# A change to a kernel

A Trainium2 kernel in Tile. Each change is traced through the code before it is run; then its result is given, and at the end why.

## The reference

~~~python
import numpy as np
import jax
import jax.numpy as jnp
def _softmax(x, axis=-1):
    return jax.nn.softmax(x, axis=axis)
def _gelu(x):
    return jax.nn.gelu(x, approximate=True)
def _silu(x):
    return jax.nn.silu(x)
def _sigmoid(x):
    return jax.nn.sigmoid(x)
def _layernorm(x, axis=-1, eps=1e-5):
    m = jnp.mean(x, axis=axis, keepdims=True)
    v = jnp.var(x, axis=axis, keepdims=True)
    return (x - m) / jnp.sqrt(v + eps)
def _scatter_add(tgt, idx, src, axis=0):
    return tgt.at[idx].add(src)
def _segment_sum(src, seg, n):
    return jax.ops.segment_sum(src, seg, n)
kernel_name = 'mk_conv_preact_d1_conv_nchw256_345500'
def setup_inputs(seed: int = 0):
    np.random.seed(seed)
    _w = jnp.asarray
    def _rec_inputs():
        import jax
        import jax.numpy as jnp
        _gk = jax.random.key(seed)
        x = -0.0005153 + 1.001 * jax.random.normal(jax.random.fold_in(_gk, 1), (16, 256, 28, 28), jnp.float32)
        return x
    x = _rec_inputs()
    def _L0_conv_setup():
        import jax, jax.numpy as jnp
        import numpy as np
        EPS = 1e-05
        def amm_conv3x3(x, centroids, w_sub, stride=1):
            B = x.shape[0]
            C, k, s = centroids.shape
            patches = jax.lax.conv_general_dilated_patches(x, (3, 3), (stride, stride), 'SAME')
            Ho, Wo = (patches.shape[2], patches.shape[3])
            p = patches.reshape(B, C, s, Ho * Wo).transpose(0, 3, 1, 2)
            d = jnp.sum(p * p, axis=-1)[..., None] - 2.0 * jnp.einsum('bncs,cks->bnck', p, centroids) + jnp.sum(centroids * centroids, axis=-1)[None, None]
            attn = jax.nn.softmax(-d, axis=-1)
            lut = jnp.einsum('cks,cso->cko', centroids, w_sub)
            out = jnp.einsum('bnck,cko->bno', attn, lut)
            return out.transpose(0, 2, 1).reshape(B, -1, Ho, Wo)
        def bn_inference(x, gamma, beta, mean, var):
            inv = gamma * jax.lax.rsqrt(var + EPS)
            return x * inv[None, :, None, None] + (beta - mean * inv)[None, :, None, None]
        def se_layer(x, w1, b1, w2, b2):
            s = jnp.mean(x, axis=(2, 3))
            s = jax.nn.relu(s @ w1 + b1)
            s = jax.nn.sigmoid(s @ w2 + b2)
            return x * s[:, :, None, None]
        key = jax.random.key(seed)
        ks = jax.random.split(key, 8)
        B, C, H, W = (16, 256, 28, 28)
        k, s, red = (16, 9, 16)
        return {'x': jax.random.normal(ks[0], (B, C, H, W), jnp.float32), 'centroids1': jax.random.normal(ks[1], (C, k, s), jnp.float32), 'wsub1': jax.random.normal(ks[2], (C, s, C), jnp.float32) * 0.05, 'bn1_gamma': jnp.ones((C,), jnp.float32), 'bn1_beta': jnp.zeros((C,), jnp.float32), 'bn1_mean': jax.random.normal(ks[3], (C,), jnp.float32), 'bn1_var': jax.random.uniform(ks[4], (C,), jnp.float32), 'centroids2': jax.random.normal(ks[5], (C, k, s), jnp.float32), 'wsub2': jax.random.normal(ks[6], (C, s, C), jnp.float32) * 0.05, 'bn2_gamma': jnp.ones((C,), jnp.float32), 'bn2_beta': jnp.zeros((C,), jnp.float32), 'bn2_mean': jax.random.normal(jax.random.fold_in(key, 10), (C,), jnp.float32), 'bn2_var': jax.random.uniform(jax.random.fold_in(key, 11), (C,), jnp.float32), 'se_w1': jax.random.normal(ks[7], (C, C // red), jnp.float32) * 0.1, 'se_b1': jnp.zeros((C // red,), jnp.float32), 'se_w2': jax.random.normal(jax.random.fold_in(key, 12), (C // red, C), jnp.float32) * 0.1, 'se_b2': jnp.zeros((C,), jnp.float32)}
    _L0_conv_all = _L0_conv_setup()
    _L0_conv_in = {k: v for k, v in _L0_conv_all.items() if k in ('centroids1', 'wsub1', 'bn1_gamma', 'bn1_beta', 'bn1_mean', 'bn1_var', 'centroids2', 'wsub2', 'bn2_gamma', 'bn2_beta', 'bn2_mean', 'bn2_var', 'se_w1', 'se_b1', 'se_w2', 'se_b2', )}
    del _L0_conv_all
    return {
        "x": x,
        "L0_conv_centroids1": _L0_conv_in["centroids1"],
        "L0_conv_wsub1": _L0_conv_in["wsub1"],
        "L0_conv_bn1_gamma": _L0_conv_in["bn1_gamma"],
        "L0_conv_bn1_beta": _L0_conv_in["bn1_beta"],
        "L0_conv_bn1_mean": _L0_conv_in["bn1_mean"],
        "L0_conv_bn1_var": _L0_conv_in["bn1_var"],
        "L0_conv_centroids2": _L0_conv_in["centroids2"],
        "L0_conv_wsub2": _L0_conv_in["wsub2"],
        "L0_conv_bn2_gamma": _L0_conv_in["bn2_gamma"],
        "L0_conv_bn2_beta": _L0_conv_in["bn2_beta"],
        "L0_conv_bn2_mean": _L0_conv_in["bn2_mean"],
        "L0_conv_bn2_var": _L0_conv_in["bn2_var"],
        "L0_conv_se_w1": _L0_conv_in["se_w1"],
        "L0_conv_se_b1": _L0_conv_in["se_b1"],
        "L0_conv_se_w2": _L0_conv_in["se_w2"],
        "L0_conv_se_b2": _L0_conv_in["se_b2"],
    }
def reference(x, L0_conv_centroids1, L0_conv_wsub1, L0_conv_bn1_gamma, L0_conv_bn1_beta, L0_conv_bn1_mean, L0_conv_bn1_var, L0_conv_centroids2, L0_conv_wsub2, L0_conv_bn2_gamma, L0_conv_bn2_beta, L0_conv_bn2_mean, L0_conv_bn2_var, L0_conv_se_w1, L0_conv_se_b1, L0_conv_se_w2, L0_conv_se_b2):
    import jax
    import jax.numpy as jnp
    def _L0_conv_ref(x, centroids1, wsub1, bn1_gamma, bn1_beta, bn1_mean, bn1_var, centroids2, wsub2, bn2_gamma, bn2_beta, bn2_mean, bn2_var, se_w1, se_b1, se_w2, se_b2):
        import jax, jax.numpy as jnp
        import numpy as np
        EPS = 1e-05
        def amm_conv3x3(x, centroids, w_sub, stride=1):
            B = x.shape[0]
            C, k, s = centroids.shape
            patches = jax.lax.conv_general_dilated_patches(x, (3, 3), (stride, stride), 'SAME')
            Ho, Wo = (patches.shape[2], patches.shape[3])
            p = patches.reshape(B, C, s, Ho * Wo).transpose(0, 3, 1, 2)
            d = jnp.sum(p * p, axis=-1)[..., None] - 2.0 * jnp.einsum('bncs,cks->bnck', p, centroids) + jnp.sum(centroids * centroids, axis=-1)[None, None]
            attn = jax.nn.softmax(-d, axis=-1)
            lut = jnp.einsum('cks,cso->cko', centroids, w_sub)
            out = jnp.einsum('bnck,cko->bno', attn, lut)
            return out.transpose(0, 2, 1).reshape(B, -1, Ho, Wo)
        def bn_inference(x, gamma, beta, mean, var):
            inv = gamma * jax.lax.rsqrt(var + EPS)
            return x * inv[None, :, None, None] + (beta - mean * inv)[None, :, None, None]
        def se_layer(x, w1, b1, w2, b2):
            s = jnp.mean(x, axis=(2, 3))
            s = jax.nn.relu(s @ w1 + b1)
            s = jax.nn.sigmoid(s @ w2 + b2)
            return x * s[:, :, None, None]
        out = amm_conv3x3(x, centroids1, wsub1, stride=1)
        out = jax.nn.relu(bn_inference(out, bn1_gamma, bn1_beta, bn1_mean, bn1_var))
        out = amm_conv3x3(out, centroids2, wsub2, stride=1)
        out = bn_inference(out, bn2_gamma, bn2_beta, bn2_mean, bn2_var)
        out = se_layer(out, se_w1, se_b1, se_w2, se_b2)
        return jax.nn.relu(out + x)
    def _gn(v, G=32, eps=1e-5):
        B_, C_, H_, W_ = v.shape
        g = v.reshape(B_, G, C_ // G, H_, W_)
        m = jnp.mean(g, axis=(2, 3, 4), keepdims=True)
        s = jnp.var(g, axis=(2, 3, 4), keepdims=True)
        return ((g - m) / jnp.sqrt(s + eps)).reshape(v.shape)
    def _ln_c(v, eps=1e-6):
        m = jnp.mean(v, axis=1, keepdims=True)
        s = jnp.var(v, axis=1, keepdims=True)
        return (v - m) / jnp.sqrt(s + eps)
    def _ln_t(v, eps=1e-5):
        m = jnp.mean(v, axis=-1, keepdims=True)
        s = jnp.var(v, axis=-1, keepdims=True)
        return (v - m) / jnp.sqrt(s + eps)
    def _to_tokens(v):
        B_, C_, H_, W_ = v.shape
        return v.reshape(B_, C_, H_ * W_).transpose(0, 2, 1)
    def _from_tokens(t, like):
        B_, C_, H_, W_ = like.shape
        return t.transpose(0, 2, 1).reshape(B_, C_, H_, W_)
    x = x + _L0_conv_ref(_gn(x), L0_conv_centroids1, L0_conv_wsub1, L0_conv_bn1_gamma, L0_conv_bn1_beta, L0_conv_bn1_mean, L0_conv_bn1_var, L0_conv_centroids2, L0_conv_wsub2, L0_conv_bn2_gamma, L0_conv_bn2_beta, L0_conv_bn2_mean, L0_conv_bn2_var, L0_conv_se_w1, L0_conv_se_b1, L0_conv_se_w2, L0_conv_se_b2)
    return x
~~~

## The kernel

This version passes the check below. Lines that stand in the diff are not repeated here, as marked.

~~~python
from contextlib import ExitStack
# ... lines 2 to 105 stand in the diff
        nc.vector.tensor_mul(sc, sc, ga)
# ... lines 107 to 158 stand in the diff
        for k in range(NB):
            for i in range(2):
                nc.vector.bn_stats(st[:, k, i, :], xs[b][:, k, i * (HW // 2) : (i + 1) * (HW // 2)])
            nc.vector.bn_aggr(mv[:, k, :], st[:, k])
# ... lines 163 to 201 stand in the diff
                nc.tensor.matmul(
                    ps[0:RED], lhsT=w1_sb[:, k, :], rhs=ysum[:, k, i : i + 1],
                    start=(n == 0), stop=(n == 2 * NB - 1),
                )
                n += 1
        hid = small.tile([RED, 1], F32, name="se_hid")
        nc.scalar.activation(hid, ps[0:RED], AF.Relu, bias=b1_sb, scale=1.0 / HW)
# ... lines 209 to 219 stand in the diff
            nc.scalar.activation(
                gt[:, k : k + 1], ps[:, k : k + 1], AF.Exp, bias=nb2_sb[:, k : k + 1], scale=-1.0
# ... lines 222 to 403 stand in the diff
~~~

## The check

Each version is built for the chip and then run in the instruction-level simulator with its race detector on. The run must end, and the outputs must be finite and agree with the reference within bounds. A version can fail by a data race, a semaphore race, a deadlock, NaN or inf, wrong values, a read of memory that it has not written, or a refusal by the build. The simulator fills memory that was never written with NaN and refuses most reads of bytes that still belong to an earlier tile. Tile gives a tile its slot at its first write; tiles of one tag take their slots in the order in which the code first writes them, while other ready work may be reordered; a deadlock over slots is found when the kernel is built. The race detector takes semaphore waits and drains, with what follows from them, as order. Queue order serves between TensorE's matmuls and transposes, except in the row-tile case below; on another engine it does not order a compute instruction's write after an earlier compute instruction's read, whatever the distance. It also counts as data races, when nothing orders them, two engines on one PSUM bank and 32-partition quadrant, reads included; two matmuls from different row tiles of one tiling mode into one bank and quadrant; and two Pool instructions in which different Q7 cores both read or both write the same 16 partitions, the cores being counted from each operand's start partition. A wait on an engine's compute instruction covers its earlier compute instructions. Most reads of SBUF or PSUM bytes last written under another tensor's name are refused, padding included.

## Change 1, to the kernel above

~~~diff
--- before.py
+++ after.py
@@ -2,104 +2,129 @@
 import concourse.bass as bass
 import concourse.tile as tile
 from concourse import mybir
-from concourse.masks import make_identity, make_block_diagonal
+from concourse.masks import make_block_diagonal
 from concourse._compat import with_exitstack
 F32 = mybir.dt.float32
 AF = mybir.ActivationFunctionType
 ALU = mybir.AluOpType
 AX = mybir.AxisListType
 PSUM = bass.MemoryType.PSUM
+DRAM = bass.MemoryType.DRAM
 P = 128
 H = W = 28
 HW = H * W
-WP = W + 2
-NPAD = WP * WP + 4
-RUN = H * WP
+NPAD = (H + 2) * W
 K = 16
-S = 9
-J = 8
-KR = 1 + J * S
-ROWS = 4
-PT = ROWS * W
-PP = ROWS * WP
-HALVES = ((0, 4), (4, 3))
-NPB = 4
+NCH = 3
+NRT = 88
+NT = NRT // 4
+NG = NT // 2
+CPAD = NRT * NCH
 GN_EPS = 1e-5
 BN_EPS = 1e-5
+PROW = [(v, 8) for v in range(7)] + [(24, 1), (27, 1)]
+ONE = 30
+MROW = (7, 15, 23)
+NROW = [r for r in range(32) if r % 8 != 7][:27]
+PXT = ((0, 384, 0, 384), (384, 400, 368, 416))
+UNITS = ((0, 2), (2, 2), (4, 2), (6, 2), (8, 2), (10, 1))
+def prow(j, s):
+    base, step = PROW[j * 3 + s % 3]
+    return base + step * (s // 3)
 @with_exitstack
 def kernel_body(
     ctx: ExitStack,
     tc: tile.TileContext,
     x: bass.AP,
-    cent1: bass.AP,
-    wsub1: bass.AP,
-    g1: bass.AP,
-    be1: bass.AP,
-    mu1: bass.AP,
-    va1: bass.AP,
-    cent2: bass.AP,
-    wsub2: bass.AP,
-    g2: bass.AP,
-    be2: bass.AP,
-    mu2: bass.AP,
-    va2: bass.AP,
+    wd1: bass.AP,
+    cw1: bass.AP,
+    ws1: bass.AP,
+    wd2: bass.AP,
+    cw2: bass.AP,
+    ws2: bass.AP,
+    nhalf: bass.AP,
+    mones: bass.AP,
+    vec: bass.AP,
     se_w1: bass.AP,
     se_b1: bass.AP,
     se_w2: bass.AP,
-    se_b2: bass.AP,
     out: bass.AP,
 ):
     nc = tc.nc
     B, C, _ = x.shape
     NB = C // P
-    NQ = C // 32
-    G = 4 * NQ
     RED = se_w1.shape[1]
-    NPAIR = 16
     const = ctx.enter_context(tc.tile_pool(name="const", bufs=1))
+    dram = ctx.enter_context(tc.tile_pool(name="dram", bufs=1, space=DRAM))
+    drot = ctx.enter_context(tc.tile_pool(name="drot", bufs=3, space=DRAM))
     small = ctx.enter_context(tc.tile_pool(name="small", bufs=3))
-    p_lg = ctx.enter_context(tc.tile_pool(name="p_lg", bufs=2, space=PSUM))
-    p_tp = ctx.enter_context(tc.tile_pool(name="p_tp", bufs=2, space=PSUM))
     p_acc = ctx.enter_context(tc.tile_pool(name="p_acc", bufs=1, space=PSUM))
-    def psum_small(n):
-        t = p_tp.tile([P, 512], F32, tag="tp", name="ps")
-        return t[:, :n]
-    ident = const.tile([P, P], F32, name="ident")
-    make_identity(nc, ident)
+    p_ring = ctx.enter_context(tc.tile_pool(name="p_ring", bufs=6, space=PSUM))
     gmat = const.tile([P, P], F32, name="gmat")
     make_block_diagonal(nc, gmat, 8)
+    ctx.enter_context(tc.manual_schedule())
+    def bank(name):
+        return p_ring.tile([P, 512], F32, tag="ps", name=name)
+    def view(t, off, dims):
+        return bass.AP(t.tensor, t.offset + off, [list(d) for d in dims])
+    DX = CPAD * NPAD
+    d_home = [dram.tile([3 * CPAD, NPAD], F32, name=f"home{i}") for i in range(2)]
+    d_pat = [dram.tile([NRT * 32, HW], F32, name=f"pat{i}") for i in range(3)]
+    d_zero = dram.tile([2, NPAD], F32, name="zero")
+    zo = const.tile([2, NPAD], F32, name="zo")
+    nc.vector.memset(zo, 1.0)
+    nc.vector.memset(zo[0:1], 0.0)
+    xpool = ctx.enter_context(tc.tile_pool(name="xpool", bufs=2))
+    def load_x(b):
+        t = xpool.tile([P, NB, HW], F32, tag="xt", name="xt")
+        nc.sync.dma_start(t, x[b].rearrange("(b p) n -> p b n", p=P))
+        xs[b] = t
+    xs = {}
+    load_x(0)
+    nc.sync.dma_start(d_zero, zo)
+    def zeros(dims):
+        return view(d_zero, 0, dims)
+    with nc.allow_non_contiguous_dma(reason="borders, once"):
+        for t in d_home:
+            nc.scalar.dma_start(view(t, 0, [[NPAD, 3 * CPAD], [29 * W, 2], [1, W]]), zeros([[0, 3 * CPAD], [0, 2], [1, W]]))
+            nc.scalar.dma_start(view(t, C * NPAD, [[DX, 3], [NPAD, CPAD - C], [1, NPAD]]), zeros([[0, 3], [0, CPAD - C], [1, NPAD]]))
+            for dx, col in ((0, 0), (2, W - 1)):
+                nc.scalar.dma_start(
+                    view(t, dx * DX + W + col, [[NPAD, CPAD], [W, H], [1, 1]]), zeros([[0, CPAD], [0, H], [1, 1]])
+                )
+    for t in d_pat:
+        nc.scalar.dma_start(view(t, 7 * HW, [[32 * HW, NRT], [8 * HW, 4], [1, HW]]), zeros([[0, NRT], [0, 4], [1, HW]]))
+        nc.scalar.dma_start(view(t, ONE * HW, [[32 * HW, NRT], [1, HW]]), view(d_zero, NPAD, [[0, NRT], [1, HW]]))
     nc.vector.tensor_scalar_mul(gmat, gmat, 1.0 / 8.0)
-    neghalf = const.tile([P, 1], F32, name="neghalf")
-    nc.vector.memset(neghalf, -0.5)
-    xn_bufs = [const.tile([P, NB, NPAD], F32, name=f"xn{i}") for i in range(3)]
-    h_bufs = [const.tile([P, NB, NPAD], F32, name=f"h{i}") for i in range(2)]
-    for t in xn_bufs + h_bufs:
-        nc.gpsimd.memset(t, 0.0)
-    pt_bufs = [const.tile([KR, NB, RUN], F32, name=f"pt{i}") for i in range(NPB)]
-    for t in pt_bufs:
-        nc.vector.memset(t[0:1], 1.0)
-    vecs = const.tile([P, 8, NB], F32, name="vecs")
+    mhalf = const.tile([P, NB], F32, name="mhalf")
+    nc.vector.memset(mhalf, -0.5)
+    def load(ap, name):
+        t = const.tile(list(ap.shape), F32, name=name)
+        nc.sync.dma_start(t, ap)
+        return t
+    vecs = load(vec, "vecs")
+    nhalf_sb = load(nhalf, "nhalf_sb")
+    mones_sb = load(mones, "mones_sb")
+    wd = [load(wd1, "wd0")]
+    cw = [load(cw1, "cw0")]
+    ws = [load(ws1, "ws0")]
+    wd.append(load(wd2, "wd1"))
+    cw.append(load(cw2, "cw1"))
+    ws.append(load(ws2, "ws1"))
     w1_sb = const.tile([P, NB, RED], F32, name="w1_sb")
+    nc.sync.dma_start(w1_sb, se_w1.rearrange("(b p) r -> p b r", p=P))
+    w2_sb = load(se_w2, "w2_sb")
     b1_sb = const.tile([RED, 1], F32, name="b1_sb")
-    w2_sb = const.tile([RED, C], F32, name="w2_sb")
+    nc.sync.dma_start(b1_sb, se_b1.rearrange("(p o) -> p o", o=1))
     nb2_sb = const.tile([P, NB], F32, name="nb2_sb")
-    with nc.allow_non_contiguous_dma(reason="per-channel vectors"):
-        for i, v in enumerate((g1, be1, mu1, va1, g2, be2, mu2, va2)):
-            nc.scalar.dma_start(vecs[:, i, :], v.rearrange("(b p) -> p b", p=P))
-        nc.scalar.dma_start(nb2_sb, se_b2.rearrange("(b p) -> p b", p=P))
-        nc.scalar.dma_start(b1_sb, se_b1.rearrange("(p o) -> p o", o=1))
-    nc.scalar.dma_start(w1_sb, se_w1.rearrange("(b p) r -> p b r", p=P))
-    nc.scalar.dma_start(w2_sb, se_w2)
-    nc.vector.tensor_scalar_mul(nb2_sb, nb2_sb, -1.0)
+    nc.vector.tensor_scalar_mul(nb2_sb, vecs[:, :, 8], -1.0)
     def rsqrt(dst, src, eps, n):
         t = small.tile([P, n], F32, name="rs_t")
         nc.gpsimd.tensor_scalar(t, src, eps, None, op0=ALU.add)
         nc.gpsimd.tensor_tensor(dst, t, mhalf[:, :n], ALU.pow)
-    mhalf = const.tile([P, NB], F32, name="mhalf")
-    nc.vector.memset(mhalf, -0.5)
     bn = []
     for l in range(2):
-        ga, be, mu, va = (vecs[:, 4 * l + i, :] for i in range(4))
+        ga, be, mu, va = (vecs[:, :, 4 * l + i] for i in range(4))
         sc = const.tile([P, NB], F32, name=f"bnsc{l}")
         sh = const.tile([P, NB], F32, name=f"bnsh{l}")
         rsqrt(sc, va, BN_EPS, NB)
@@ -107,52 +132,32 @@
         nc.vector.tensor_mul(sh, mu, sc)
         nc.vector.tensor_sub(sh, be, sh)
         bn.append((sc, sh))
-    wd = [const.tile([KR, G, P], F32, name=f"wd{l}") for l in range(2)]
-    lut = [const.tile([P, G, C], F32, name=f"lut{l}") for l in range(2)]
-    def setup_layer(l, cent, wsub, spool):
-        wdl, lutl = wd[l], lut[l]
-        nc.vector.memset(wdl, 0.0)
-        cv = cent.rearrange("(q j r) s k -> r j s q k", j=J, r=4)
-        wv = wsub.rearrange("(q j r) s o -> r s j q o", j=J, r=4)
-        for j in range(J):
-            for r in range(4):
-                nc.scalar.dma_start(
-                    wdl[1 + j : KR : J, r * NQ : (r + 1) * NQ, j * K : (j + 1) * K],
-                    cv[r, j],
-                )
-        for r in range(4):
-            ws = spool.tile([KR, NQ, C], F32, name="ws")
-            nc.gpsimd.memset(ws[0:1], 0.0)
-            for s in range(S):
-                nc.sync.dma_start(ws[1 + J * s : 1 + J * (s + 1)], wv[r, s])
-            for qi in range(NQ):
-                g = r * NQ + qi
-                ps = psum_small(C)
-                nc.tensor.matmul(ps, lhsT=wdl[:, g, :], rhs=ws[:, qi, :], start=True, stop=True)
-                nc.scalar.copy(lutl[:, g, :], ps)
-        wf = wdl.rearrange("p g m -> p (g m)")
-        for c0 in range(0, G * P, 512):
-            sq = spool.tile([KR, 512], F32, name="sq")
-            nc.vector.tensor_mul(sq, wf[:, c0 : c0 + 512], wf[:, c0 : c0 + 512])
-            ps = psum_small(512)
-            nc.tensor.matmul(ps[0:1], lhsT=neghalf[0:KR], rhs=sq, start=True, stop=True)
-            nc.scalar.copy(wf[0:1, c0 : c0 + 512], ps[0:1])
-    def inner(t, b, r0=0, nr=H):
-        v = t[:, b, 0 : WP * WP].rearrange("p (r w) -> p r w", w=WP)
-        return v[:, 1 + r0 : 1 + r0 + nr, 1 : 1 + W]
-    with tc.tile_pool(name="setup", bufs=2) as spool:
-        setup_layer(0, cent1, wsub1, spool)
-        setup_layer(1, cent2, wsub2, spool)
-    xpool = ctx.enter_context(tc.tile_pool(name="xpool", bufs=3))
-    ypool = ctx.enter_context(tc.tile_pool(name="ypool", bufs=1))
-    zpool = ctx.enter_context(tc.tile_pool(name="zpool", bufs=5))
-    apool = ctx.enter_context(tc.tile_pool(name="apool", bufs=3))
-    xs = {}
-    def load_x(b):
-        t = xpool.tile([P, NB, HW], F32, name="xt")
-        nc.sync.dma_start(t, x[b].rearrange("(b p) n -> p b n", p=P))
-        xs[b] = t
+    spool_cm = tc.tile_pool(name="setup", bufs=2)
+    def setup_codes(l, spool):
+        wf = wd[l].rearrange("p t m -> p (t m)")
+        n = NT * 64
+        for c0 in range(0, n, 512):
+            m = min(512, n - c0)
+            sq = spool.tile([P, 512], F32, name="sq")
+            nc.gpsimd.tensor_tensor(sq[:, :m], wf[:, c0 : c0 + m], wf[:, c0 : c0 + m], ALU.mult)
+            ps = bank("sqp")
+            nc.tensor.matmul(ps[:, :m], lhsT=nhalf_sb, rhs=sq[:, :m], start=True, stop=True)
+            nc.vector.tensor_add(wf[:, c0 : c0 + m], wf[:, c0 : c0 + m], ps[:, :m])
+        nc.vector.tensor_add(wd[l], wd[l], mones_sb.unsqueeze(1).to_broadcast([P, NT, 64]))
+    with spool_cm as spool:
+        setup_codes(0, spool)
+        setup_codes(1, spool)
+    hpool = ctx.enter_context(tc.tile_pool(name="hpool", bufs=1))
+    ppool = ctx.enter_context(tc.tile_pool(name="ppool", bufs=5))
+    tpool = ctx.enter_context(tc.tile_pool(name="tpool", bufs=5))
+    epool = ctx.enter_context(tc.tile_pool(name="epool", bufs=8))
+    npool = ctx.enter_context(tc.tile_pool(name="npool", bufs=4))
+    rpool = ctx.enter_context(tc.tile_pool(name="rpool", bufs=2))
+    mxs = [const.tile([P, 8, 32], F32, name=f"mx{i}") for i in range(2)]
+    for t in mxs:
+        nc.vector.memset(t, 0.0)
     gst = {}
+    nrm = {}
     def gn_stats(b):
         st = small.tile([P, NB, 2, 6], F32, name="gn_st")
         mv = small.tile([P, NB, 2], F32, name="gn_mv")
@@ -163,39 +168,61 @@
         gst[b] = mv
     def gn_mean(b):
         mv = gst[b]
-        ps = psum_small(2 * NB)
+        ps = bank("gnp")[:, : 2 * NB]
         nc.tensor.matmul(ps, lhsT=gmat, rhs=mv.rearrange("p b t -> p (b t)"), start=True, stop=True)
-        gm = small.tile([P, NB, 2], F32, name="gn_gm")
+        gm = small.tile([P, NB, 2], F32, name="gn_gm", bufs=6)
         nc.vector.tensor_copy(gm.rearrange("p b t -> p (b t)"), ps)
         dv = small.tile([P, NB], F32, name="gn_dv")
         nc.vector.tensor_sub(dv, mv[:, :, 0], gm[:, :, 0])
         nc.vector.tensor_mul(dv, dv, dv)
         gst[b] = gm, dv
     def gn_var(b):
-        gm, dv = gst[b]
-        ps = psum_small(NB)
+        gm, dv = gst.pop(b)
+        ps = bank("gnp")[:, :NB]
         nc.tensor.matmul(ps, lhsT=gmat, rhs=dv, start=True, stop=True)
         var = small.tile([P, NB], F32, name="gn_var")
         nc.vector.tensor_add(var, gm[:, :, 1], ps)
-        rstd = small.tile([P, NB], F32, name="gn_rstd")
+        rstd = small.tile([P, NB], F32, name="gn_rstd", bufs=6)
         rsqrt(rstd, var, GN_EPS, NB)
-        gst[b] = gm, rstd
+        nrm[b] = gm, rstd
+    homes = {}
     def gn_apply(b):
-        gm, rstd = gst.pop(b)
+        gm, rstd = nrm[b]
+        t = hpool.tile([P, NB, HW], F32, tag="xn", name="xn")
+        xt = xs.pop(b)
         for k in range(NB):
-            nc.vector.tensor_scalar(
-                inner(xn_bufs[b % 3], k),
-                xs[b][:, k].rearrange("p (r w) -> p r w", w=W),
-                gm[:, k, 0:1],
-                rstd[:, k : k + 1],
-                op0=ALU.subtract,
-                op1=ALU.mult,
-            )
+            nc.gpsimd.tensor_scalar(
+                t[:, k], xt[:, k], gm[:, k, 0:1], rstd[:, k : k + 1], op0=ALU.subtract, op1=ALU.mult
+            )
+        homes[0, b] = t
+    def pat_of(l, b):
+        if l == 0:
+            return d_pat[2 if b == 1 else 0]
+        return d_pat[0 if b == B - 1 else 1]
+    def to_home(l, b, part):
+        src, dst = homes[l, b], d_home[l]
+        if part == 0:
+            nc.sync.dma_start(view(dst, DX + W, [[NPAD, P], [P * NPAD, NB], [1, HW]]), src)
+            return
+        k, dx = (part - 1) // 2, 2 * ((part - 1) % 2)
+        img = src[:, k].rearrange("p (r w) -> p r w", w=W)
+        to = dx * DX + k * P * NPAD + W
+        if dx == 0:
+            nc.sync.dma_start(view(dst, to + 1, [[NPAD, P], [W, H], [1, W - 1]]), img[:, :, 0 : W - 1])
+        else:
+            nc.sync.dma_start(view(dst, to, [[NPAD, P], [W, H], [1, W - 1]]), img[:, :, 1:W])
+    def to_pat(l, b, n):
+        dx, j = n // 3, n % 3
+        base, step = PROW[j * 3 + dx]
+        nc.sync.dma_start(
+            view(pat_of(l, b), base * HW, [[32 * HW, NRT], [step * HW, 3], [1, HW]]),
+            view(d_home[l], dx * DX + j * NPAD, [[3 * NPAD, NRT], [W, 3], [1, HW]]),
+        )
     ys = {}
     se = {}
     def se_hidden(b):
         _, ysum = ys[b]
-        ps = psum_small(1)
+        ps = bank("sep")[:, :1]
         n = 0
         for k in range(NB):
             for i in range(2):
@@ -209,11 +236,10 @@
         se[b] = hid
     def se_gate(b):
         hid = se[b]
-        ps = psum_small(NB)
+        ps = bank("sep")[:, :NB]
         for k in range(NB):
             nc.tensor.matmul(
-                ps[:, k : k + 1], lhsT=w2_sb[:, k * P : (k + 1) * P], rhs=hid,
-                start=True, stop=True,
+                ps[:, k : k + 1], lhsT=w2_sb[:, k * P : (k + 1) * P], rhs=hid, start=True, stop=True
             )
         gt = small.tile([P, NB], F32, name="se_gt")
         for k in range(NB):
@@ -222,182 +248,310 @@
             )
         nc.vector.tensor_scalar_add(gt, gt, 1.0)
         nc.vector.reciprocal(gt, gt)
-        se[b] = gt
-    def finish(b):
-        gt = se.pop(b)
-        y, _ = ys.pop(b)
-        xt = xs.pop(b)
-        for k in range(NB):
-            yk = y[:, k].rearrange("p (r w) -> p r w", w=W)
-            nc.vector.scalar_tensor_tensor(
-                yk, yk, gt[:, k : k + 1], inner(xn_bufs[b % 3], k), op0=ALU.mult, op1=ALU.add
-            )
-        nc.vector.scalar_tensor_tensor(y, y, 0.0, xt, op0=ALU.max, op1=ALU.add)
-        nc.sync.dma_start(out[b].rearrange("(b p) n -> p b n", p=P), y)
-    def im2col(l, b, n):
-        q, r = n % 4, n // 4
-        src = xn_bufs[b % 3] if l == 0 else h_bufs[b % 2]
-        t = pt_bufs[im2col.count % NPB]
-        im2col.count += 1
-        for s in range(S):
-            off = (s // 3) * WP + s % 3
+        gm, rstd = nrm[b]
+        nb = small.tile([P, NB], F32, name="se_nb")
+        nc.vector.tensor_mul(nb, gm[:, :, 0], rstd)
+        nc.vector.tensor_scalar_mul(nb, nb, -1.0)
+        se[b] = gt, nb
+    def finish(b, k):
+        gt, nb = se[b]
+        y, _ = ys[b]
+        _, rstd = nrm[b]
+        xt = xs[b]
+        nc.scalar.activation(y[:, k], y[:, k], AF.Identity, bias=nb[:, k : k + 1], scale=gt[:, k : k + 1])
+        nc.vector.scalar_tensor_tensor(y[:, k], xt[:, k], rstd[:, k : k + 1], y[:, k], op0=ALU.mult, op1=ALU.add)
+        nc.vector.scalar_tensor_tensor(y[:, k], y[:, k], 0.0, xt[:, k], op0=ALU.max, op1=ALU.add)
+    def store(b):
+        nc.sync.dma_start(out[b].rearrange("(b p) n -> p b n", p=P), ys.pop(b)[0])
+        for d in (se, nrm, xs):
+            d.pop(b)
+    def patches(u):
+        g0, ng = u["span"]
+        px, n, wpx, wn = u["px"]
+        pt = ppool.tile([P, 4, 416], F32, tag="pt", name="pt")
+        nc.sync.dma_start(
+            pt[:, : 2 * ng, :wn],
+            view(pat_of(u["l"], u["b"]), 2 * g0 * P * HW + wpx, [[HW, P], [P * HW, 2 * ng], [1, wn]]),
+        )
+        u["pt"] = pt
+        u["mx"] = mxs[u["n"] % 2]
+    def logits(u, gi, first, rows, n):
+        l, g = u["l"], u["span"][0] + gi
+        bs = [bank("lg") for _ in range(4)]
+        for i in range(4):
+            for h in range(2):
+                nc.tensor.matmul(
+                    bs[i][64 * h : 64 * h + 64, :n],
+                    lhsT=wd[l][32 * i : 32 * i + rows, 2 * g + h, :],
+                    rhs=u["pt"][32 * i : 32 * i + rows, 2 * gi + h, first : first + n],
+                    start=True, stop=True,
+                )
+        return bs
+    def a_logits(u, gi):
+        u["lg", gi] = logits(u, gi, 0, 31, u["px"][3])
+    def a_turn(u, gi):
+        n = u["px"][3]
+        zs = []
+        for i in range(4):
+            z = tpool.tile([P, 416], F32, tag="z", name="z")
+            nc.vector.transpose(z[:, :n], u["lg", gi][i][:, :n])
+            zs.append(z)
+        u["z", gi] = zs
+        del u["lg", gi]
+    def a_max(u, gi):
+        n = u["px"][3]
+        for i, z in enumerate(u.pop(("z", gi))):
+            nc.vector.tensor_reduce(
+                u["mx"][:, 4 * gi + i].rearrange("p (c b) -> p b c", c=2)[:, : n // 32],
+                z[:, :n].rearrange("p (b c k) -> p b c k", c=2, k=K),
+                axis=AX.X, op=ALU.max,
+            )
+    def m_turn(u):
+        ng = u["span"][1]
+        mt = small.tile([P, 8, 32], F32, name="mt")
+        nc.vector.transpose(
+            mt[:, : 4 * ng].rearrange("p a b -> p (a b)"), u["mx"][:, : 4 * ng].rearrange("p a b -> p (a b)")
+        )
+        u["mt"] = mt
+    def m_out(u):
+        ng = u["span"][1]
+        d = drot.tile([2 * 8 * 64, 32], F32, tag="dm", name="dm")
+        for h in range(2):
             nc.sync.dma_start(
-                t[1 + J * s : 1 + J * (s + 1)],
-                src[32 * q + r : 32 * q + r + 4 * J - 3 : 4, :, off : off + RUN],
-            )
-        return t
-    im2col.count = 0
-    def logits(u):
-        l, g, pt, k, (t0, nt) = u["l"], u["g"], u["pt"], u["k"], u["half"]
-        lg = p_lg.tile([P, 512], F32, tag="lg", name="lg")
-        for i in range(nt):
-            c0 = (t0 + i) * PP
+                view(d, h * 16384, [[32, 64], [2048, 4 * ng], [1, 32]]), u["mt"][64 * h : 64 * h + 64, : 4 * ng]
+            )
+        u["dm"] = d
+    def m_in(u):
+        px, n, wpx, _ = u["px"]
+        ng = u["span"][1]
+        for h in range(2):
+            nc.sync.dma_start(
+                u["pt"][7::8, h : 2 * ng : 2, px - wpx : px - wpx + n],
+                view(u["dm"], h * 16384 + px - wpx, [[512, 16], [8192, ng], [1, n]]),
+            )
+    def b_logits(u, gi):
+        px, n, wpx, _ = u["px"]
+        u["lg", gi] = logits(u, gi, px - wpx, 31, n)
+    def b_exp(u, gi):
+        n = u["px"][1]
+        es = []
+        for bk in u.pop(("lg", gi)):
+            e = epool.tile([P, 400], F32, tag="e", name="e")
+            nc.scalar.activation(e[:, :n], bk[:, :n], AF.Exp, scale=2.0)
+            es.append(e)
+        u["e", gi] = es
+    def b_num(u, gi):
+        l, g, n = u["l"], u["span"][0] + gi, u["px"][1]
+        bs = [bank("nm") for _ in range(2)]
+        for i, e in enumerate(u.pop(("e", gi))):
+            for h in range(2):
+                nc.tensor.matmul(
+                    bs[h][32 * i : 32 * i + 32, :n],
+                    lhsT=cw[l][64 * h : 64 * h + 64, g, i, :],
+                    rhs=e[64 * h : 64 * h + 64, :n],
+                    start=True, stop=True,
+                )
+        u["nm", gi] = bs
+    def b_keep(u, gi):
+        n, ng = u["px"][1], u["span"][1]
+        if gi == 0:
+            u["q"] = npool.tile([P, 4 * 400], F32, tag="q", name="q")
+        for h, bk in enumerate(u.pop(("nm", gi))):
+            nc.scalar.copy(u["q"][:, (2 * gi + h) * n : (2 * gi + h + 1) * n], bk[:, :n])
+    def s_out(u):
+        m = 2 * u["span"][1] * u["px"][1]
+        u["ds"] = drot.tile([16, 1600], F32, tag="ds", name="ds")
+        nc.sync.dma_start(view(u["ds"], 0, [[m, 16], [1, m]]), u["q"][7::8, :m])
+    def s_in(u):
+        m = 2 * u["span"][1] * u["px"][1] // 8
+        u["sp"] = small.tile([P, 200], F32, name="sp")
+        nc.sync.dma_start(u["sp"][:, :m], view(u["ds"], 0, [[m, P], [1, m]]))
+    def r_make(u):
+        m = 2 * u["span"][1] * u["px"][1] // 8
+        sp = u["sp"][:, :m]
+        nc.scalar.activation(sp, sp, AF.Ln)
+        nc.scalar.activation(sp, sp, AF.Exp, scale=-1.0)
+    def r_out(u):
+        m = 2 * u["span"][1] * u["px"][1] // 8
+        u["dr"] = drot.tile([16, 1600], F32, tag="dr", name="dr")
+        nc.sync.dma_start(view(u["dr"], 0, [[m, P], [1, m]]), u["sp"][:, :m])
+    def r_in(u):
+        m = 2 * u["span"][1] * u["px"][1]
+        u["rt"] = rts[u["n"] % 2]
+        nc.sync.dma_start(u["rt"][7::8, :m], view(u["dr"], 0, [[m, 16], [1, m]]))
+    MASK = [31] * 32
+    for ni, r in enumerate(NROW):
+        MASK[r] = MROW[ni // 9]
+    for r in MROW:
+        MASK[r] = r
+    def c_scale(u, gi):
+        n = u["px"][1]
+        for h in range(2):
+            a = (2 * gi + h) * n
+            rb = rpool.tile([P, 400], F32, tag="rb", name="rb", bufs=3)
+            nc.vector.stream_shuffle(rb[:, :n], u["rt"][:, a : a + n], MASK)
+            nc.gpsimd.tensor_tensor(u["q"][:, a : a + n], u["q"][:, a : a + n], rb[:, :n], ALU.mult)
+    def c_look(u, gi, o):
+        l, g, n = u["l"], u["span"][0] + gi, u["px"][1]
+        key = l, u["b"], u["pi"], o
+        if g == 0:
+            accs[key] = p_acc.tile([P, 512], F32, tag=f"acc{o}", name=f"acc{o}")
+        for h in range(2):
+            a = (2 * gi + h) * n
             nc.tensor.matmul(
-                lg[:PP, i * P : (i + 1) * P], lhsT=pt[:, k, c0 : c0 + PP], rhs=wd[l][:, g, :],
-                start=True, stop=True,
-            )
-        n = nt * J
-        lv = lg[:PP, : nt * P].rearrange("p (n k) -> p n k", k=K)
-        mx = small.tile([PP, n], F32, tag="mx", name="mx")
-        nc.vector.tensor_reduce(mx, lv, axis=AX.X, op=ALU.max)
-        z = zpool.tile([PP, 4 * P], F32, name="z")
-        zv = z[:, : nt * P].rearrange("p (n k) -> p n k", k=K)
-        nc.vector.tensor_tensor(zv, lv, mx.unsqueeze(2).to_broadcast([PP, n, K]), ALU.subtract)
-        nc.scalar.activation(z[:, : nt * P], z[:, : nt * P], AF.Exp, scale=2.0)
-        u["z"], u["zv"], u["n"] = z, zv, n
-    def normalise(u):
-        zv, n = u["zv"], u["n"]
-        sm = small.tile([PP, n], F32, tag="sm", name="sm")
-        nc.vector.tensor_reduce(sm, zv, axis=AX.X, op=ALU.add)
-        nc.vector.reciprocal(sm, sm)
-        nc.gpsimd.tensor_tensor(zv, zv, sm.unsqueeze(2).to_broadcast([PP, n, K]), ALU.mult)
-    def transpose(u):
-        z, nt = u["z"], u["half"][1]
-        tp = p_tp.tile([P, 512], F32, tag="tp", name="tp")
-        for i in range(nt):
-            nc.tensor.transpose(tp[:, i * PP : (i + 1) * PP], z[:, i * P : (i + 1) * P], ident[:PP, :PP])
-        at = apool.tile([P, 4 * PT], F32, name="at")
-        nc.scalar.copy(
-            at[:, : nt * PT].rearrange("p (r w) -> p r w", w=W),
-            tp[:, : nt * PP].rearrange("p (r w) -> p r w", w=WP)[:, :, 0:W],
-        )
-        u["at"] = at
-    def lookup(u):
-        l, g, hi, nt, acc = u["l"], u["g"], u["hi"], u["half"][1], u["acc"]
-        for o in range(NB):
-            if u["first"]:
-                acc[o, hi] = p_acc.tile([P, 512], F32, tag=f"acc{o}{hi}", name=f"acc{o}{hi}")
-            nc.tensor.matmul(
-                acc[o, hi][:, : nt * PT], lhsT=lut[l][:, g, o * P : (o + 1) * P],
-                rhs=u["at"][:, : nt * PT], start=u["first"], stop=u["last"],
-            )
-        if u["last"]:
-            evacuate(u)
-    def evacuate(u):
-        l, b, hi, (t0, nt), acc = u["l"], u["b"], u["hi"], u["half"], u["acc"]
+                accs[key][:, :n], lhsT=ws[l][:, 2 * g + h, o * P : (o + 1) * P], rhs=u["q"][:, a : a + n],
+                start=(g == 0 and h == 0), stop=(g == NG - 1 and h == 1),
+            )
+        if g == NG - 1:
+            evacuate(u, o, accs.pop(key))
+    accs = {}
+    def evacuate(u, o, acc):
+        l, b, pi = u["l"], u["b"], u["pi"]
+        px, n = u["px"][:2]
         sc, sh = bn[l]
-        if l == 1 and b not in ys:
-            y = ypool.tile([P, NB, HW], F32, name="y")
-            ysum = small.tile([P, NB, 2], F32, name="ysum")
-            ys[b] = y, ysum
-        for o in range(NB):
-            a = acc[o, hi][:, : nt * PT]
-            if l == 0:
-                nc.scalar.activation(
-                    inner(h_bufs[b % 2], o, t0 * ROWS, nt * ROWS),
-                    a.rearrange("p (r w) -> p r w", w=W),
-                    AF.Relu, bias=sh[:, o : o + 1], scale=sc[:, o : o + 1],
-                )
-            else:
-                y, ysum = ys[b]
-                nc.scalar.activation(
-                    y[:, o, t0 * PT : (t0 + nt) * PT], a, AF.Identity,
-                    bias=sh[:, o : o + 1], scale=sc[:, o : o + 1],
-                    accum_out=ysum[:, o, hi : hi + 1],
-                )
+        if l == 0:
+            if (1, b) not in homes:
+                homes[1, b] = hpool.tile([P, NB, HW], F32, tag="h", name="h")
+            nc.scalar.activation(
+                homes[1, b][:, o, px : px + n], acc[:, :n], AF.Relu,
+                bias=sh[:, o : o + 1], scale=sc[:, o : o + 1],
+            )
+        else:
+            if b not in ys:
+                y = hpool.tile([P, NB, HW], F32, tag="y", name="y")
+                ysum = small.tile([P, NB, 2], F32, name="ysum")
+                ys[b] = y, ysum
+            y, ysum = ys[b]
+            nc.scalar.activation(
+                y[:, o, px : px + n], acc[:, :n], AF.Identity,
+                bias=sh[:, o : o + 1], scale=sc[:, o : o + 1], accum_out=ysum[:, o, pi : pi + 1],
+            )
+    rts = [const.tile([P, 1600], F32, name=f"rt{i}") for i in range(2)]
+    for t in rts:
+        nc.gpsimd.memset(t, 0.0)
     stages = [(0, 0)]
     for b in range(B):
         if b + 1 < B:
             stages.append((0, b + 1))
         stages.append((1, b))
-    pairs = [(l, b, n) for l, b in stages for n in range(NPAIR)]
-    units = []
-    accs = {}
-    for pi, (l, b, n) in enumerate(pairs):
-        for k in range(NB):
-            for hi, half in enumerate(HALVES):
-                units.append({
-                    "l": l, "b": b, "pi": pi, "k": k, "hi": hi, "half": half,
-                    "g": (n // 4) * NQ + k * 4 + n % 4,
-                    "first": n == 0 and k == 0, "last": n == NPAIR - 1 and k == NB - 1,
-                    "acc": accs.setdefault((l, b), {}),
-                })
-    NU = NPAIR * NB * 2
+    NS = 2 * NG
+    LB, LN, LC = 3, 4, 9
     jobs = {}
+    def at(slot, half, f, *a):
+        jobs.setdefault((slot, half), []).append((f, a))
+    n = nu = 0
     for si, (l, b) in enumerate(stages):
-        if l == 0 and b >= 1 and b + 1 < B:
-            t = si * NU
-            for at, f in ((20, load_x), (30, gn_stats), (36, gn_mean), (40, gn_var), (44, gn_apply)):
-                jobs.setdefault(t + at, []).append((f, b + 1))
+        for pi, px in enumerate(PXT):
+            for g0, ng in UNITS:
+                u = {"l": l, "b": b, "pi": pi, "px": px, "span": (g0, ng), "n": nu}
+                nu += 1
+                for gi in range(ng):
+                    s = n + gi
+                    at(s, 0, a_logits, u, gi)
+                    at(s, 1, a_turn, u, gi)
+                    at(s, 8, a_max, u, gi)
+                    at(s + LB, 5, b_logits, u, gi)
+                    at(s + LB, 6, b_exp, u, gi)
+                    at(s + LN, 3, b_num, u, gi)
+                    at(s + LN, 4, b_keep, u, gi)
+                    at(s + LC - 1, 2, c_scale, u, gi)
+                    at(s + LC, 2, c_look, u, gi, 0)
+                    at(s + LC, 7, c_look, u, gi, 1)
+                at(n - 4, 9, patches, u)
+                e = n + ng - 1
+                at(e, 9, m_turn, u)
+                at(e, 9, m_out, u)
+                at(e + 1, 4, m_in, u)
+                at(e + LN, 7, s_out, u)
+                at(e + LN + 1, 4, s_in, u)
+                at(e + LN + 1, 7, r_make, u)
+                at(e + LN + 1, 9, r_out, u)
+                at(e + LN + 2, 4, r_in, u)
+                n += ng
+    NSLOT = n
+    def prep(l, b, t, near):
+        for i in range(5):
+            at(t + i // 2, 4, to_home, l, b, i)
+        for i in range(9):
+            at(t + 3 + (i // 2 if near else i), 8, to_pat, l, b, i)
+    for si, (l, b) in enumerate(stages):
+        t = si * NS
+        if l == 0 and b >= 2:
+            t0 = t - NS
+            at(t0, 9, load_x, b)
+            for k, f in enumerate((gn_stats, gn_mean, gn_var, gn_apply)):
+                at(t0 + 2 + k, 9, f, b)
+            prep(0, b, t0 + 6, False)
         if l == 1:
-            t = (si + 1) * NU
-            for at, f in ((7, se_hidden), (9, se_gate), (12, finish)):
-                jobs.setdefault(t + at, []).append((f, b))
+            near = b in (0, B - 1)
+            prep(1, b, t - NS + (LC if near else 0), near)
+            te = t + NS + LC
+            at(te - 1, 9, load_x, b)
+            at(te + 1, 9, se_hidden, b)
+            at(te + 2, 9, se_gate, b)
+            for k in range(NB):
+                at(te + 3 + k, 9, finish, b, k)
+            at(te + 5, 9, store, b)
     for b in range(min(2, B)):
-        load_x(b)
-        gn_stats(b)
-        gn_mean(b)
-        gn_var(b)
-        gn_apply(b)
-    AHEAD = NPB - 1
-    pts = {pi: im2col(*pairs[pi]) for pi in range(min(AHEAD, len(pairs)))}
-    LN, LT, LL = 1, 3, 4
-    for t in range(len(units) + 16):
-        if t < len(units):
-            u = units[t]
-            if u["k"] == 0 and u["hi"] == 0 and u["pi"] + AHEAD < len(pairs):
-                pts[u["pi"] + AHEAD] = im2col(*pairs[u["pi"] + AHEAD])
-            u["pt"] = pts[u["pi"]]
-            logits(u)
-        if 0 <= t - LN < len(units):
-            normalise(units[t - LN])
-        if 0 <= t - LT < len(units):
-            transpose(units[t - LT])
-        if 0 <= t - LL < len(units):
-            lookup(units[t - LL])
-            units[t - LL] = None
-        for f, b in jobs.pop(t, ()):
+        if b:
+            load_x(b)
+        for f in (gn_stats, gn_mean, gn_var, gn_apply):
             f(b)
-    assert not jobs
-_INS = (
-    "x",
-    "L0_conv_centroids1", "L0_conv_wsub1",
-    "L0_conv_bn1_gamma", "L0_conv_bn1_beta", "L0_conv_bn1_mean", "L0_conv_bn1_var",
-    "L0_conv_centroids2", "L0_conv_wsub2",
-    "L0_conv_bn2_gamma", "L0_conv_bn2_beta", "L0_conv_bn2_mean", "L0_conv_bn2_var",
-    "L0_conv_se_w1", "L0_conv_se_b1", "L0_conv_se_w2", "L0_conv_se_b2",
-)
+        for i in range(5):
+            to_home(0, b, i)
+        for i in range(9):
+            to_pat(0, b, i)
+    for key in sorted(jobs):
+        for f, a in jobs[key]:
+            f(*a)
+_NAMES = ("L0_conv_centroids", "L0_conv_wsub")
+def _lay_out(inputs):
+    import numpy as np
+    f = lambda n: np.asarray(inputs[n], dtype=np.float32)
+    x = f("x")
+    bsz, ch = x.shape[:2]
+    arrays = {"in_x": x.reshape(bsz, ch, -1)}
+    for l in ("1", "2"):
+        cent, wsub = f(_NAMES[0] + l), f(_NAMES[1] + l)
+        wd = np.zeros((P, NT, 64), np.float32)
+        cw = np.zeros((P, NG, 4, 32), np.float32)
+        ws = np.zeros((P, NT, ch), np.float32)
+        for c in range(ch):
+            rt, j = divmod(c, NCH)
+            t, i = divmod(rt, 4)
+            g, h = divmod(t, 2)
+            for s in range(9):
+                r = NROW[9 * j + s]
+                wd[32 * i + prow(j, s), t, K * j : K * j + K] = cent[c, :, s]
+                cw[64 * h + K * j : 64 * h + K * j + K, g, i, r] = cent[c, :, s]
+                ws[32 * i + r, t] = wsub[c, s]
+        for h in range(2):
+            for j in range(4):
+                cw[64 * h + K * j : 64 * h + K * j + K, :, :, 8 * j + 7] = 1.0
+        arrays["in_wd" + l], arrays["in_cw" + l], arrays["in_ws" + l] = wd, cw, ws
+    nhalf = np.zeros((P, P), np.float32)
+    mones = np.zeros((P, 64), np.float32)
+    for i in range(4):
+        nhalf[32 * i : 32 * i + 32, 32 * i + ONE] = -0.5
+        for j in range(NCH):
+            mones[32 * i + MROW[j], K * j : K * j + K] = -1.0
+    arrays["in_nhalf"], arrays["in_mones"] = nhalf, mones
+    names = [f"L0_conv_bn{l}_{v}" for l in "12" for v in ("gamma", "beta", "mean", "var")] + ["L0_conv_se_b2"]
+    arrays["in_vec"] = np.stack([f(n).reshape(-1, P).T for n in names], axis=2)
+    for n in ("se_w1", "se_b1", "se_w2"):
+        arrays["in_" + n] = f("L0_conv_" + n)
+    return {n: np.ascontiguousarray(a) for n, a in arrays.items()}, x.shape
 def kernel(**inputs):
-    import numpy as _np
     import concourse.bacc as _bacc
     import concourse.tile as _tile
     from concourse import mybir as _mybir
     from concourse.bass_utils import run_bass_kernel_spmd as _run
     nc = _bacc.Bacc("TRN2", target_bir_lowering=False, num_devices=1)
-    arrays, args = {}, []
-    for name in _INS:
-        a = _np.asarray(inputs[name])
-        if name == "x":
-            shape = a.shape
-            a = a.reshape(shape[0], shape[1], -1)
-        elif "centroids" in name:
-            a = a.transpose(0, 2, 1)
-        a = _np.ascontiguousarray(a)
-        arrays[f"in_{name}_dram"] = a
-        args.append(nc.dram_tensor(f"in_{name}_dram", a.shape, _mybir.dt.from_np(a.dtype), kind="ExternalInput").ap())
-    flat = arrays["in_x_dram"].shape
+    arrays, shape = _lay_out(inputs)
+    args = [nc.dram_tensor(n, a.shape, _mybir.dt.from_np(a.dtype), kind="ExternalInput").ap() for n, a in arrays.items()]
+    flat = arrays["in_x"].shape
     args.append(nc.dram_tensor("out_0_dram", flat, _mybir.dt.float32, kind="ExternalOutput").ap())
-    with _tile.TileContext(nc, schedule_with_timeline_sim=True) as tc:
+    with _tile.TileContext(nc) as tc:
         kernel_body(tc, *args)
     r = _run(nc, [arrays], core_ids=[0])
     return r.results[0]["out_0_dram"].reshape(shape)
~~~

### Trace

1. Hunks in order.
- Constants: padded home rows (NPAD = 840), 88 groups of three channels, pixel tiles PXT, units of one or two groups.
- Setup: host-made tables (wd, cw, ws, nhalf, mones, vec), DRAM tiles d_home/d_pat/d_zero, DRAM pool drot, PSUM ring of 6 banks tag "ps" plus acc0/acc1, `manual_schedule()`.
- setup_codes: adds code norms and -1 rows into wd.
- Group norm and finish: apply moves to Pool, tile xn; x is reloaded before finish.
- Patch path: to_home, to_pat, patches.
- Unit stages a_*, m_*, b_*, s_*, r_*, c_*, and evacuate.
- Slot/half scheduler, then `_lay_out` and `kernel`.

2. Are the DRAM patches complete before they are read? Home copy dx holds x[r, w+dx-1] at (r+1)*28+w. `img[:, :, 0 : W - 1]` goes to column 1 for dx=0, and `img[:, :, 1:W]` to column 0 for dx=2. The zero DMAs cover columns 0 and 27, rows 0 and 29, and channels 256..263. to_pat writes bases 0..6 with step 8 (rows 0-6, 8-14, 16-22), then 24-26 and 27-29. The zero DMA writes 7, 15, 23, 31 and the ones DMA writes 30. All 32 rows are written, and `prow` gives the same row for each (j, s). No NaN enters here.

3. Pass A and the max. wd row 30 becomes -0.5|c|^2 through nhalf; rows 7/15/23 hold -1 against zero patch rows. `rows` = 31, so row 31 is never multiplied. Widths 384 and 416 are multiples of 32 for the transpose. z places quadrant q=2h+j//2, c=j%2, so mx column is 16c+b. After m_turn, partition 64h+16j+b holds 32 pixels. m_out puts a at 2048, j at 512 and b at 32. m_in reads 8192*gi + 512*(4i+j) into partition 32i+8j+7. These agree. Unwritten mx blocks were memset to zero. For the second pixel tile the offset 384-368=16 is used in both m_in and b_logits.

4. Is the softmax right? Group j=3 has zero codes, so its sum is 16. Each real sum includes the term of the maximum, near 1, so Ln is finite. The sums sit at rows 7, 15, 23, 31; s_out and s_in flatten 16*m as 128*(m/8), with m 1536, 1600, 768 or 800, all divisible by 8. MASK sends nine rows of NROW to each MROW within a quadrant, and rt rows outside 7::8 were memset. Indices of cw [64h+16j, g, i, r] and ws [32i+r, 2g+h] match the matmuls. The arithmetic closes.

5. PSUM. Do two row tiles meet in one bank? In logits, row tile i writes only `bs[i]`, with h choosing the column tile. In b_num, row tile 64h writes only `bs[h]`, with i choosing the quadrant. Different column tiles of a bank may run together; the Trainium skill's PSUM page forbids only different row tiles. Each matmul starts and stops in its own quadrants, so the clear of `has_written` harms nothing. acc0/acc1 have own banks, started at g=0,h=0 and stopped at g=10,h=1. Total 6+2=8 banks. Within a slot the order is four lg, turned; two nm, kept; four lg, exponentiated: never more than four unread at once.

6. Slots in program order: is any old tile read after a successor's first write?
- pt (5): last read n+4 half 5; fifth successor loads at n+6, or n+5 half 9 with a one-group unit between.
- q (4): last read n+10 half 7; fourth successor writes at n+12, or n+11 half 4 with a one-group unit.
- z (5), e (8): read before the following batch is allocated.
- rt (2): last shuffle n+9 half 2; next writer n+11 or n+10 half 4.
- gm/rstd have 6 slots for about three live later images.
- h: for b=1 first write NS+19, to_home of b=0 at NS+9..NS+11. y: first write 31NS+19 for b=15, store of b=14 at 31NS+14.
Every reuse follows its last reader, so no cycle appears.

7. Does any prep precede its data? (0,0) evacuates last at slot 21+9 = NS+8 half 7; prep(1,0) begins NS+9 half 4, to_pat ends NS+16 half 8, patches start 2NS-4 = NS+18. For b=15: evacuation 30NS+8, prep 30NS+9, and pat0 is free since stage 29 has issued its loads. For (0,2): to_pat runs to t-5 half 8, patches at t-4 half 9. d_pat[0] serves (0,0), then (0,2); (0,1) has d_pat[2]. Writers precede readers, and the waits between the DMAs come from tracked tile accesses.

8. Finish: se_hidden at te+1 follows evacuation at t+NS+8, te = t+NS+9. `load_x` at te-1 refills xs[b] after gn_apply popped it. y*gt - m*rstd + x*rstd, then max with 0 plus x, equals the reference.

9. SBUF in bytes per partition, 32-byte padded. const: gmat 512, zo 3360, wd 11264, cw 11264, ws 45056, nhalf/mones 768, w1/w2 1152, mx 2048, rt 12800, small vectors about 320: about 88544. xt 12544, hpool 18816, pt 33280, z 8320, e 12800, q 25600, rb 4800, mt 3072, sp 2400, other small about 1440. Sum about 211616 against 208 KiB = 212992 (the Trainium skill's SBUF page gives about 208 KiB usable). It fits by little over 1 KiB; the setup pool closes before hpool opens.

10. Operand legality. Pool touches SBUF only (sq, apply, scale). Vector has one PSUM input in `tensor_add`. Operand partitions start at 0/32/64/96. Partition steps of 8 are on DMAs, in dim 0. Argument order in `arrays` matches the signature, in_x through in_se_w2, then out.

11. Weighing: no certain fault was found. The riskiest new accesses are the shared-bank tiled matmuls, closed by `bs[i]` and `bs[h]` giving each row tile its own bank, and the tight SBUF total, which fits. The forecast is a pass, with space and unseen builder checks as the remaining risk.

Verdict before the run: it passes the check (chance of passing: 80 in 100).

### Result

The version passed the check. It also gave the right result on a Trainium2 chip.

## Why change 1 passed

A near version produced NaN or inf:

~~~text
NonfiniteError: pat1_82 has 36864 nan elements, 18.75%
~~~

From that version to this one:

~~~diff
--- before.py
+++ after.py
@@ -470,9 +470,9 @@
                 n += ng
     NSLOT = n
-    def prep(l, b, t):
+    def prep(l, b, t, near):
         for i in range(5):
             at(t + i // 2, 4, to_home, l, b, i)
         for i in range(9):
-            at(t + 3 + i, 8, to_pat, l, b, i)
+            at(t + 3 + (i // 2 if near else i), 8, to_pat, l, b, i)
     for si, (l, b) in enumerate(stages):
         t = si * NS
@@ -482,7 +482,8 @@
             for k, f in enumerate((gn_stats, gn_mean, gn_var, gn_apply)):
                 at(t0 + 2 + k, 9, f, b)
-            prep(0, b, t0 + 6)
+            prep(0, b, t0 + 6, False)
         if l == 1:
-            prep(1, b, t - NS + (0 if 0 < b < B - 1 else 9))
+            near = b in (0, B - 1)
+            prep(1, b, t - NS + (LC if near else 0), near)
             te = t + NS + LC
             at(te - 1, 9, load_x, b)
~~~

The most fragile place is the order in which the code emits writers and readers of the DRAM patch tiles. For image 0 of layer 1, the last evacuation falls at slot NS+8 (NS = 22), so `prep` cannot start before NS+9. The first `patches` load is emitted at 2NS-4 = NS+18, half 9. With `(i // 2 if near else i)`, the nine `to_pat` copies fall at NS+12 to NS+16, half 8, and all precede the load.

In the near version, `at(t + 3 + i, 8, to_pat, l, b, i)` put them at NS+12 to NS+20. Copies 7 and 8 came after the first load. By `PROW` they fill rows 5, 13, 21 and 27, 28, 29: six of every 32, or 18.75%. That load reads 512 rows by 384 pixels, 196608 elements, and 18.75% of them is 36864, the message's count. `pat1` is `d_pat[1]`, which `pat_of` gives layer 1 for image 0; it had no earlier contents in those rows. The second unit loads at NS+20, half 9, after copy 8.

The deciding rule comes from the code: `sorted(jobs)` fixes program order, and a read emitted before its writer gets the old contents. For image 15 the same order would have read finite older rows of `d_pat[0]`; not run.

The trace in hindsight. Step 7 decided it: "to_pat ends NS+16 half 8, patches start 2NS-4 = NS+18" recounts correctly and is the margin that the near version lacked. It did not work out the middle layer-1 images; their copies fall at t-NS+3 to t-NS+11, also before t-4. Step 9's 211616 bytes recounts, leaving about 1,200 below about 208 KiB, and the build accepted the space. Step 7's "waits between the DMAs come from tracked tile accesses" rested on the builder's handling of `bass.AP` views, which the printed code does not show. The passing check settles that for this version, as it does step 10's operand legality; the run on the chip gave the right result as well.

To carry over. When a hand-made schedule stages data through a reused DRAM buffer, compute the slot of the last copy and of the first load for every image, edge images above all, since their producer finishes later relative to the load.
